# A change to a kernel

A Trainium2 kernel in raw Bass. Each change is traced through the code before it is run; then its result is given, and at the end why.

## The inputs

The reference program's inputs, by name, type and shape:

~~~text
x: float32 [3327, 128]
adj: float32 [3327, 3327]
L0_gnn_W: float32 [128, 128]
L0_gnn_b: float32 [128]
L1_gnn_Wq: float32 [1024, 128]
L1_gnn_Wk: float32 [1024, 128]
L1_gnn_Wv: float32 [1024, 128]
L1_gnn_Wo: float32 [128, 1024]
L2_gnn_W: float32 [128, 128]
L2_gnn_b: float32 [128]
L3_gnn_weight: float32 [128, 128]
L3_gnn_att_src: float32 [1, 128]
L3_gnn_att_dst: float32 [1, 128]
~~~

## The kernel

This version passes the check below. Parts that the changes do not touch are left out, as marked.

~~~python
from contextlib import ExitStack
import concourse.bass as bass
from concourse import mybir
F32 = mybir.dt.float32
F32R = mybir.dt.float32r
ALU = mybir.AluOpType
ACT = mybir.ActivationFunctionType
AX = mybir.AxisListType
P = 128
N = 3327
F = 128
BLOCKS = -(-N // P)
NP = BLOCKS * P
FULL = (BLOCKS - 1) * P
LAST = N - FULL
HALF = BLOCKS // 2
HEADS = 8
BATCHES = 128
QCOLS = HEADS * F
VG = HEADS + 1
SCALE = float(F) ** -0.5
EPS = 1e-5
BANK = 512
SPLITS = 2
PARTS = SPLITS * HEADS
KROWS = SPLITS * PARTS
SCORE_ROWS = KROWS + SPLITS
LOWER = P // 2
GROUPS = NP * P
VROWS = NP + 2
LOAD = 16
PART_BUFS = 4
EDGE_LOADS = 3
# ... lines 34 to 46 stand in the diff
    def __call__(self, ins):
        self.n += 1
        ins.then_inc(self.sem, 1)
        self.eng.wait_ge(self.sem, self.n)
class Memory:
    def __init__(self, nc, stack):
        self.nc, self.stack, self.used = nc, stack, []
        stack.callback(self.clear)
    def clear(self):
        if self.used:
            self.nc.clear_and_free_semaphores(self.used)
            self.nc.all_engine_barrier()
    def sb(self, name, shape, dt=F32):
        return self.stack.enter_context(self.nc.sbuf_tensor(name, list(shape), dt))
    def sem(self, name):
        self.used.append(self.nc.alloc_semaphore(name))
        return self.used[-1]
    def sems(self, name, n):
        return [self.sem(f"{name}{k}") for k in range(n)]
def bcast(ap, n):
    p, a = ap.shape
    return ap.unsqueeze(2).to_broadcast([p, a, n])
def inverse_root(nc, link, root, tmp, value):
    v = nc.vector
    link(v.reciprocal(root, root))
    link(v.tensor_tensor(tmp, root, root, ALU.mult))
    link(v.tensor_tensor(tmp, tmp, value, ALU.mult))
    link(v.tensor_scalar(tmp, tmp, -0.5, 1.5, ALU.mult, ALU.add))
    link(v.tensor_tensor(root, root, tmp, ALU.mult))
def layer_norm(nc, dve, link, x, sq, norm):
    v = nc.vector
    stat, tmp, rstd = norm.stat, norm.tmp, norm.rstd
    link(v.reduce_sum(stat[:, :], x[:, :, :], AX.X))
    link(v.tensor_scalar(stat[:, :], stat[:, :], 1.0 / F, None, ALU.mult))
# ... lines 81 to 86 left out
    v.tensor_tensor(x[:, :, :], x[:, :, :], bcast(rstd[:, :], F), ALU.mult).then_inc(norm.done, 1)
# ... lines 88 to 90 left out
class Norm:
    def __init__(self, mem, name):
        self.stat, self.tmp, self.rstd = (mem.sb(f"{name}_{x}", [P, BLOCKS]) for x in ("stat", "tmp", "rstd"))
        self.var_ready, self.root_ready, self.done = (mem.sem(f"{name}_{x}") for x in (
            "var_ready", "root_ready", "norm_done"))
def setup_phase(nc, keep, x_in, b0, b2, att_src, att_dst, o_rows):
    with ExitStack() as stack:
        mem = Memory(nc, stack)
        tail = mem.sb("o_tail", [VG, P])
        zeroed, ident_made, loaded = mem.sem("zeroed"), mem.sem("ident_made"), mem.sem("setup_loaded")
# ... lines 101 to 114 left out
        def _(sp):
            sp.dma_start(keep.bias0[:, :], b0.partition_broadcast(P)).then_inc(loaded, LOAD)
            sp.dma_start(keep.bias2[:, :], b2.partition_broadcast(P)).then_inc(loaded, LOAD)
            sp.dma_start(keep.att_src[:, :], att_src[0].partition_broadcast(P)).then_inc(loaded, LOAD)
            sp.dma_start(keep.att_dst[:, :], att_dst.rearrange("a f -> f a")).then_inc(loaded, LOAD)
            sp.wait_ge(zeroed, 2)
            sp.dma_start(keep.x[:, 0:BLOCKS - 1, :], x_in[0:FULL].rearrange("(i p) f -> p i f", p=P)
                         ).then_inc(loaded, LOAD)
            sp.dma_start(keep.x[0:LAST, BLOCKS - 1, :], x_in[FULL:N]).then_inc(loaded, LOAD)
            sp.dma_start(o_rows[:, N * P:NP * P], tail[:, :]).then_inc(loaded, LOAD)
            sp.wait_ge(loaded, 7 * LOAD)
def adjacency_phase(nc, keep, adj, adj_t):
    regular = adj[0:FULL].rearrange("(i p) m -> i p m", p=P)
    flat_t = adj_t.rearrange("i p j q -> i p (j q)")
    with ExitStack() as stack:
        mem = Memory(nc, stack)
# ... lines 131 to 134 left out
        loaded = mem.sems("adj_loaded", 2)
        padded, summed = mem.sem("adj_padded"), mem.sem("adj_summed")
        turned = mem.sems("half_turned", 2)
        copied = mem.sems("half_copied", 2)
        stored = mem.sems("adj_stored", 2)
# ... lines 140 to 142 left out
        def _(sp):
            def load(i, b):
                sp.dma_start(nat[b][:, 0:N], regular[i]).then_inc(loaded[b], LOAD)
# ... lines 146 to 148 left out
            def store(i, b):
                for h in range(2):
                    sp.wait_ge(copied[h], i + 1)
                sp.dma_start(flat_t[i], tr[b][:, :]).then_inc(stored[b], LOAD)
            load(0, 0)
            load(1, 1)
            with sp.Fori(0, BLOCKS // 2 - 2) as t:
                for b in range(2):
                    store(2 * t + b, b)
                    free(2 * t + b + 2)
                    load(2 * t + b + 2, b)
            store(BLOCKS - 4, 0)
            free(BLOCKS - 2)
            load(BLOCKS - 2, 0)
            store(BLOCKS - 3, 1)
            free(BLOCKS - 1)
            sp.wait_ge(padded, 3)
            sp.dma_start(nat[1][0:112, 0:N], adj[FULL:FULL + 112]).then_inc(loaded[1], LOAD)
            sp.dma_start(nat[1][112:LAST, 0:N], adj[FULL + 112:N]).then_inc(loaded[1], LOAD)
            store(BLOCKS - 2, 0)
            store(BLOCKS - 1, 1)
            for b in range(2):
                sp.wait_ge(stored[b], LOAD * BLOCKS // 2)
        @block.tensor
        def _(pe):
            def turn(i, b, loads):
                pe.wait_ge(loaded[b], loads)
                for h in range(2):
                    pe.wait_ge(copied[h], i)
                    for j in range(HALF * h, HALF * (h + 1)):
                        col = 2048 * h + P * (j - HALF * h)
                        ins = nc.tensor.transpose(keep.ps[:, col:col + P], nat[b][:, P * j:P * (j + 1)],
                                                  keep.ident[:, :])
                    ins.then_inc(turned[h], 1)
            pe.wait_ge(padded, 2)
            with pe.Fori(0, BLOCKS // 2 - 1) as t:
                for b in range(2):
                    turn(2 * t + b, b, (t + 1) * LOAD)
            turn(BLOCKS - 2, 0, BLOCKS // 2 * LOAD)
            turn(BLOCKS - 1, 1, (BLOCKS // 2 + 1) * LOAD)
        @block.scalar
        def _(act):
            with act.Fori(0, BLOCKS // 2) as t:
                for b in range(2):
                    act.wait_ge(stored[b], t * LOAD)
# ... lines 194 to 203 left out
        def _(dve):
            def row_sum(i, b, loads):
                dve.wait_ge(loaded[b], loads)
# ... lines 207 to 212 left out
            with dve.Fori(0, BLOCKS // 2 - 1) as t:
# ... lines 214 to 229 left out
def gcn_phase(nc, keep, adj_t, weight, deg, bias, inner):
# ... lines 231 to 233 left out
    with ExitStack() as stack:
        mem = Memory(nc, stack)
# ... lines 236 to 244 left out
        loaded, acc_ready = mem.sems(name + "loaded", 2), mem.sems(name + "acc_ready", 2)
        added, scaled, done = mem.sems(name + "added", 2), mem.sems(name + "scaled", 2), mem.sems(name + "done", 2)
        chain = mem.sem(name + "chain")
        ps = keep.ps
        w_col = NP
        acc = [ps[:, BANK * b:BANK * b + F] for b in range(2)]
        block = stack.enter_context(nc.Block())
        @block.sync
        def _(sp):
            sp.dma_start(w[:, :], weight).then_inc(w_loaded, LOAD)
            with sp.Fori(0, BLOCKS // 2) as t:
                for b in range(2):
                    sp.wait_ge(acc_ready[b], t)
                    sp.dma_start(tile[b][:, :, :].rearrange("p j q -> p (j q)"),
                                 flat_t[2 * t + b]).then_inc(loaded[b], LOAD)
        @block.tensor
        def _(pe):
# ... lines 262 to 270 left out
            for i in range(BLOCKS):
                ins = nc.tensor.matmul(ps[:, P * i:P * (i + 1)], x_t[:, i, :], rhs[:, :], start=True, stop=True)
            ins.then_inc(projected, 1)
            pe.wait_ge(z_ready, 1)
            with pe.Fori(0, BLOCKS // 2) as t:
                for b in range(2):
                    pe.wait_ge(loaded[b], (t + 1) * LOAD)
                    pe.wait_ge(added[b], t)
                    for j in range(BLOCKS):
                        ins = nc.tensor.matmul(acc[b], tile[b][:, j, :], z[:, j, :],
                                               start=j == 0, stop=j == BLOCKS - 1)
                    ins.then_inc(acc_ready[b], 1)
        @block.vector
        def _(dve):
# ... lines 285 to 300 left out
            with dve.Fori(0, BLOCKS // 2) as t:
# ... lines 302 to 324 left out
def projection_phase(nc, keep, weights, parts_of, norms_of, v_ext):
    with ExitStack() as stack:
        mem = Memory(nc, stack)
# ... lines 328 to 338 left out
        stored = mem.sems("qk_stored", PART_BUFS)
        v_projected, v_copied, v_stored = mem.sem("v_projected"), mem.sem("v_copied"), mem.sems("v_stored", 2)
        ps = keep.ps
        units = 2 * BLOCKS
        v_groups = [(r, min(r + BANK, NP)) for r in range(0, NP, BANK)]
        per_group = BANK // P
        def slot(u):
            return ps[:, QCOLS * (u % 3):QCOLS * (u % 3 + 1)]
        def part(b, s):
            return parts[b][:, s].rearrange("p h c -> p (h c)").bitcast(F32R)
        def v_bank(h, rows):
            at = BANK * (6 + h % 2)
# ... lines 351 to 357 left out
        def _(sp):
            for n, weight in enumerate(weights):
                sp.dma_start(w[:, n], weight.rearrange("(c h) f -> c h f", h=HEADS)).then_inc(w_loaded, LOAD)
            for u in range(units):
# ... lines 362 to 369 left out
                if g is not None:
                    begin, end = v_groups[g]
# ... lines 372 to 376 left out
                    sp.dma_start(v_ext[lower:P, begin + 1:end + 1], v_rows[g % 2][lower:P, 0:end - begin, :]
                                 ).then_inc(v_stored[g % 2], LOAD)
            for b in range(PART_BUFS):
                sp.wait_ge(stored[b], units // PART_BUFS * 2 * LOAD)
# ... lines 381 to 383 left out
        def _(pe):
            for i in range(BLOCKS):
                ins = nc.tensor.transpose(ps[:, P * i:P * (i + 1)], keep.x[:, i, :], keep.ident[:, :])
            ins.then_inc(x_turned, 1)
            pe.wait_ge(w_loaded, 3 * LOAD)
            pe.wait_ge(x_copied, 3)
            for n in range(3):
                for h in range(HEADS):
                    col = QCOLS * n + P * h
                    ins = nc.tensor.transpose(ps[:, col:col + P], w[:, n, h, :], keep.ident[:, :])
            ins.then_inc(w_turned, 1)
            pe.wait_ge(w_copied, 2)
            for u in range(units):
# ... lines 397 to 399 left out
                for c in range(0, QCOLS, BANK):
                    ins = nc.tensor.matmul(slot(u)[:, c:c + BANK], x_t[:, P * i:P * (i + 1)],
                                           w_t[:, u % 2, c // P:(c + BANK) // P, :].rearrange("p h c -> p (h c)"),
                                           start=True, stop=True)
                ins.then_inc(projected, 1)
                g = v_group_after(u)
                if g is not None:
                    begin, end = v_groups[g]
                    for h in range(HEADS):
                        if HEADS * g + h >= 2:
                            pe.wait_ge(v_copied, HEADS * g + h - 1)
                        nc.tensor.matmul(v_bank(h, end - begin), w_t[:, 2, h, :], x_t[:, begin:end],
                                         start=True, stop=True).then_inc(v_projected, 1)
        @block.scalar
        def _(act):
            act.wait_ge(x_turned, 1)
            nc.scalar.activation(x_t[:, 0:4 * BANK], ps[:, 0:4 * BANK], ACT.Copy).then_inc(x_copied, 1)
# ... lines 417 to 420 left out
            for u in range(units):
                b = u % PART_BUFS
                if u >= PART_BUFS:
                    act.wait_ge(stored[b], u // PART_BUFS * 2 * LOAD)
                act.wait_ge(projected, u + 1)
                nc.scalar.activation(part(b, 0), slot(u), ACT.Copy
# ... lines 427 to 429 left out
                nc.scalar.activation(square[u % 2][:, :, :].rearrange("p h c -> p (h c)"), slot(u), ACT.Square
                                     ).then_inc(squared, 1)
                g = v_group_after(u)
                if g is not None:
                    begin, end = v_groups[g]
                    if g >= 2:
                        act.wait_ge(v_stored[g % 2], 2 * LOAD * (g // 2))
                    for h in range(HEADS):
                        act.wait_ge(v_projected, HEADS * g + h + 1)
                        nc.scalar.activation(v_rows[g % 2][:, 0:end - begin, h], v_bank(h, end - begin), ACT.Copy
# ... lines 440 to 445 left out
        def _(dve):
# ... lines 447 to 449 left out
            v.tensor_copy(x_t[:, 4 * BANK:N], ps[:, 4 * BANK:N]).then_inc(x_copied, 1)
# ... lines 451 to 453 left out
            for u in range(units):
                b = u % PART_BUFS
                if u >= PART_BUFS:
                    dve.wait_ge(stored[b], u // PART_BUFS * 2 * LOAD)
                dve.wait_ge(rounded, u + 1)
                dve.wait_ge(squared, u + 1)
                v.tensor_tensor(part(b, 1), slot(u), part(b, 0), ALU.subtract).then_inc(rested, 1)
                v.reduce_sum(norm[b][:, :], square[u % 2][:, :, :].rearrange("p h c -> p c h"), AX.X
                             ).then_inc(normed, 1)
def by_batch(parts):
    return bass.AP(parts.tensor, 0, [[N, BATCHES], [GROUPS, PARTS], [1, NP]])
def load_k(sp, tile, row, k_d, sem):
    for a in range(SPLITS):
        sp.dma_start(tile[row + PARTS * a:row + PARTS * (a + 1), :], k_d).then_inc(sem, LOAD)
def load_q(sp, tile, row, n, q_d, sem):
    for a in range(KROWS // HEADS):
        s = a // SPLITS
        sp.dma_start(tile[row + HEADS * a:row + HEADS * (a + 1), 0:n], q_d[HEADS * s:HEADS * (s + 1)]).then_inc(sem, LOAD)
K_LOADS, Q_LOADS = SPLITS, KROWS // HEADS
def row_max_phase(nc, keep, adj, k_parts, q_parts, top):
    k_of, q_of = by_batch(k_parts), by_batch(q_parts)
    with ExitStack() as stack:
        mem = Memory(nc, stack)
        nat = mem.sb("max_nat", [P, NP])
        k_tile = [mem.sb(f"max_k{b}", [KROWS, NP]) for b in range(2)]
        q_tile = [mem.sb(f"max_q{b}", [KROWS, P]) for b in range(2)]
        junk = [mem.sb(f"max_junk{b}", [P, BANK]) for b in range(2)]
        segs = [mem.sb(f"max_segs{b}", [P, 8]) for b in range(2)]
        row_top = mem.sb("max_row_top", [P, BLOCKS, BATCHES])
        padded, loaded = mem.sem("max_padded"), mem.sems("max_loaded", 2)
        nat_loaded, nat_scaled = mem.sem("max_nat_loaded"), mem.sem("max_nat_scaled")
        scored, maxed = mem.sems("max_scored", 8), mem.sems("max_maxed", 8)
        topped, top_turned, top_copied = mem.sems("max_topped", 2), mem.sem("max_top_turned"), mem.sem("max_top_copied")
        ps = keep.ps
        pairs = BATCHES // 2
# ... lines 489 to 491 left out
        def _(sp):
            sp.wait_ge(padded, 1)
            with sp.Fori(0, BLOCKS) as i:
                for b in range(2):
                    sp.wait_ge(topped[b], i * pairs)
                sp.dma_start(nat[0:112, 0:N], adj[bass.ds(i * P, 112)]).then_inc(nat_loaded, LOAD)
                sp.dma_start(nat[112:127, 0:N], adj[bass.ds(i * P + 112, 15)]).then_inc(nat_loaded, LOAD)
                last_row = nc.s_assert_within(i * P + (P - 1) - i // (BLOCKS - 1), P - 1, N - 1,
                                              skip_runtime_bounds_check_because="i // 25 is 1 for the last i alone")
                sp.dma_start(nat[127:P, 0:N], adj[bass.ds(last_row, 1)]).then_inc(nat_loaded, LOAD)
                with sp.Fori(0, pairs) as t:
                    for b in range(2):
                        d = 2 * t + b
                        sp.wait_ge(topped[b], i * pairs + t)
                        load_k(sp, k_tile[b], 0, k_of[d], loaded[b])
                        load_q(sp, q_tile[b], 0, P, q_of[d, :, bass.ds(i * P, P)], loaded[b])
        @block.tensor
        def _(pe):
            with pe.Fori(0, BLOCKS) as i:
                with pe.Fori(0, pairs) as t:
                    for b in range(2):
                        pe.wait_ge(loaded[b], (i * pairs + t + 1) * ((K_LOADS + Q_LOADS) * LOAD))
                        for s, (j, n) in enumerate(blocks_of):
                            pe.wait_ge(maxed[s], i * BATCHES + 2 * t + b)
                            nc.tensor.matmul(ps[:, BANK * s:BANK * s + n * P], q_tile[b][:, :].bitcast(F32R),
                                             k_tile[b][:, P * j:P * (j + n)].bitcast(F32R),
                                             start=True, stop=True).then_inc(scored[s], 1)
            for b in range(2):
                pe.wait_ge(topped[b], BLOCKS * pairs)
            for i in range(BLOCKS):
                ins = nc.tensor.transpose(ps[:, P * i:P * (i + 1)], row_top[:, i, :], keep.ident[:, :])
            ins.then_inc(top_turned, 1)
# ... lines 524 to 527 left out
        def _(act):
            act.wait_ge(padded, 1)
            with act.Fori(0, BLOCKS) as i:
                act.wait_ge(nat_loaded, (i + 1) * (3 * LOAD))
                nc.scalar.activation(nat[:, :], nat[:, :], ACT.Copy, scale=2.0 / SCALE).then_inc(nat_scaled, 1)
        @block.vector
        def _(dve):
            v = nc.vector
            with dve.Fori(0, BLOCKS) as i:
                with dve.Fori(0, pairs) as t:
                    for b in range(2):
                        count = i * BATCHES + 2 * t + b
                        ready = count + 1
                        scaled = i + 1
                        for value in (count, ready, scaled):
                            dve.compute_val(value)
                        for s, (j, n) in enumerate(blocks_of):
# ... lines 545 to 548 left out
                            dve.wait_ge(scored[s], ready)
                            if s >= 2:
                                dve.wait_ge(maxed[s - 2], ready)
                            elif s < 2:
                                dve.wait_ge(maxed[6 + s], count)
                            v.tensor_tensor_reduce(
                                out=junk[s % 2][:, 0:cols], in0=ps[:, BANK * s:BANK * s + cols],
                                in1=nat[:, P * j:P * j + cols], scale=1.0, scalar=-3.0e38, op0=ALU.add,
                                op1=ALU.max, accum_out=segs[b][:, s:s + 1]).then_inc(maxed[s], 1)
                        for s in range(8):
                            dve.wait_ge(maxed[s], ready)
# ... lines 560 to 563 left out
def bound_phase(nc, keep, q_norms, k_norms, top, flag):
    with ExitStack() as stack:
        mem = Memory(nc, stack)
# ... lines 567 to 574 left out
        def _(sp):
            sp.dma_start(k_len[:, :], k_norms[0:BATCHES * N].rearrange("(d n) -> d n", n=N)).then_inc(k_loaded, LOAD)
            sp.dma_start(q_len[:, :], q_norms[0:BATCHES * N].rearrange("(d n) -> d n", n=N)).then_inc(q_loaded, LOAD)
# ... lines 578 to 600 left out
        @block.gpsimd
        def _(pool):
            pool.wait_ge(mosts, 2)
            nc.gpsimd.partition_all_reduce(all_most[:, :], most[:, :], P, bass.bass_isa.ReduceOp.max).then_inc(most_known, 1)
def shift_phase(nc, keep, top, q_shift):
    with ExitStack() as stack:
        mem = Memory(nc, stack)
        part = [mem.sb(f"s_part{s}", [P, NP]) for s in range(SPLITS)]
        rounded, rested, stored = mem.sem("s_rounded"), mem.sem("s_rested"), mem.sem("s_stored")
        block = stack.enter_context(nc.Block())
        @block.sync
        def _(sp):
            sp.wait_ge(rounded, 1)
            sp.dma_start(q_shift[0], part[0][:, :]).then_inc(stored, LOAD)
            sp.wait_ge(rested, 1)
            sp.dma_start(q_shift[1], part[1][:, :]).then_inc(stored, LOAD)
            sp.wait_ge(stored, SPLITS * LOAD)
        @block.vector
        def _(dve):
            v = nc.vector
            v.tensor_scalar(part[0][:, :].bitcast(F32R), top[:, :], -1.0, None, ALU.mult).then_inc(rounded, 1)
            dve.wait_ge(rounded, 1)
            v.scalar_tensor_tensor(out=part[1][:, :].bitcast(F32R), in0=top[:, :], scalar=-1.0,
                                   in1=part[0][:, :].bitcast(F32R), op0=ALU.mult, op1=ALU.subtract).then_inc(rested, 1)
def attention_phase(nc, keep, group, pool_blocks, adj_t, k_parts, q_parts, q_shift, v_ext, o_rows):
    first, chunks, nb = group
    width = nb * P
    acc_cols = nb * 32
    k_of, q_of = by_batch(k_parts), by_batch(q_parts)
    v_of = bass.AP(v_ext.tensor, VROWS * VG + (BATCHES - 1) * BLOCKS * VG,
                   [[(VROWS - BLOCKS) * VG, BATCHES], [VROWS * VG, P], [1, VG * BLOCKS]])
    o_of = bass.AP(o_rows.tensor, 0, [[N, BATCHES], [GROUPS, VG], [1, NP]])
    shift_of = q_shift.rearrange("s d n -> d s n")
# ... lines 634 to 639 stand in the diff
    pool_rank = [sum(by_pool[:j]) for j in range(BLOCKS)]
# ... lines 641 to 659 stand in the diff
        mem = Memory(nc, stack)
        adj_c = mem.sb(name + "adj", [P, BLOCKS, width])
# ... lines 662 to 682 stand in the diff
            b, j = divmod(k, BLOCKS)
            return (b * n_sets + set_of[j]) % ring
# ... lines 685 to 800 stand in the diff
                for k in range(units):
                    b, j = divmod(k, BLOCKS)
                    batch = (c * turns + t) * 2 + b
                    if by_pool[j]:
                        if factors and b == 0:
# ... lines 806 to 818 stand in the diff
                    turn(c, t, False)
        @block.gpsimd
        def _(pool):
            for b in range(2):
                nc.gpsimd.memset(k_tile[b][:, :], 1.0).then_inc(cleared, 1)
            if n_pool:
                with pool.Fori(0, chunks) as c:
                    with pool.Fori(0, turns) as t:
                        for k in range(units):
                            b, j = divmod(k, BLOCKS)
                            if by_pool[j]:
                                if b == 0:
                                    pool.wait_ge(factored, c * n_pool + (pool_rank[j] + 1))
                                pool.wait_ge(scores_exped, ((c * turns + t) * 2 + b) * n_pool + (pool_rank[j] + 1))
                                nc.gpsimd.tensor_tensor(flat(k), flat(k), adj_c[:, j, :],
                                                        ALU.mult).then_inc(multiplied, 1)
        @block.vector
        def _(dve):
            v = nc.vector
# ... lines 838 to 844 stand in the diff
                    for k in range(units):
                        b, j = divmod(k, BLOCKS)
                        batch = (c * turns + t) * 2 + b
# ... lines 848 to 862 stand in the diff
    with ExitStack() as stack:
        mem = Memory(nc, stack)
        w = mem.sb("wo", [P, P, HEADS])
        w_t = mem.sb("wo_t", [P, HEADS, F])
        o = [mem.sb(f"o_rows{b}", [P, VG, P]) for b in range(2)]
        inv = [mem.sb(f"o_inv{b}", [P, P]) for b in range(2)]
        o_t = [mem.sb(f"o_t{b}", [P, HEADS, P]) for b in range(2)]
        sq = mem.sb("wo_sq", [P, BLOCKS, F])
        norm = Norm(mem, "wo")
        w_loaded, w_turned, w_copied = mem.sem("wo_loaded"), mem.sem("wo_turned"), mem.sem("wo_copied")
        loaded, inverted, scaled = mem.sems("o_loaded", 2), mem.sems("o_inverted", 2), mem.sems("o_scaled", 2)
        turned, copied = mem.sems("o_turned", 2), mem.sems("o_copied", 2)
        projected, added = mem.sems("o_projected", 2), mem.sems("o_added", 2)
        chain = mem.sem("wo_chain")
        ps = keep.ps
        block = stack.enter_context(nc.Block())
        @block.sync
        def _(sp):
            sp.dma_start(w[:, :, :].rearrange("p c h -> p (c h)"), wo).then_inc(w_loaded, LOAD)
            with sp.Fori(0, BLOCKS // 2) as t:
                for b in range(2):
                    sp.wait_ge(turned[b], t)
                    sp.dma_start(o[b][:, :, :], rows[2 * t + b]).then_inc(loaded[b], LOAD)
        @block.tensor
        def _(pe):
            pe.wait_ge(w_loaded, LOAD)
            for h in range(HEADS):
                ins = nc.tensor.transpose(ps[:, P * h:P * (h + 1)], w[:, :, h], keep.ident[:, :])
            ins.then_inc(w_turned, 1)
            pe.wait_ge(w_copied, 1)
            with pe.Fori(0, BLOCKS // 2) as t:
                for b in range(2):
                    pe.wait_ge(scaled[b], t + 1)
                    pe.wait_ge(copied[b], t)
                    for h in range(HEADS):
                        at = QCOLS * b + P * h
                        ins = nc.tensor.transpose(ps[:, at:at + P], o[b][:, h, :], keep.ident[:, :])
                    ins.then_inc(turned[b], 1)
                for b in range(2):
                    pe.wait_ge(copied[b], t + 1)
                    pe.wait_ge(added[b], t)
                    at = BANK * (4 + b)
                    for h in range(HEADS):
                        ins = nc.tensor.matmul(ps[:, at:at + F], o_t[b][:, h, :], w_t[:, h, :],
                                               start=h == 0, stop=h == HEADS - 1)
                    ins.then_inc(projected[b], 1)
        @block.scalar
        def _(act):
            act.wait_ge(w_copied, 1)
            with act.Fori(0, BLOCKS // 2) as t:
# ... lines 913 to 919 left out
        def _(dve):
# ... lines 921 to 923 left out
            with dve.Fori(0, BLOCKS // 2) as t:
                for b in range(2):
                    dve.wait_ge(loaded[b], (t + 1) * LOAD)
# ... lines 927 to 931 left out
                for b in range(2):
                    x_i = x[:, bass.ds(2 * t + b, 1), :].rearrange("p a f -> p (a f)")
                    dve.wait_ge(projected[b], t + 1)
                    v.tensor_tensor(x_i, ps[:, BANK * (4 + b):BANK * (4 + b) + F], x_i, ALU.add).then_inc(added[b], 1)
            for b in range(2):
                dve.wait_ge(added[b], BLOCKS // 2)
            layer_norm(nc, dve, Chain(dve, chain), x, sq, norm)
def edge_phase(nc, keep, adj, weight, out):
    regular = adj[0:FULL].rearrange("(i p) m -> i p m", p=P)
    x = keep.x
    with ExitStack() as stack:
        mem = Memory(nc, stack)
# ... lines 944 to 953 left out
        both = [mem.sb(f"e_both{b}", [P, NP]) for b in range(2)]
        sq = both[0][:, :].rearrange("p (i f) -> p i f", f=F)
# ... lines 956 to 966 left out
        loaded = mem.sems("e_loaded", EDGE_LOADS)
# ... lines 968 to 973 left out
        ps = keep.ps
        w_ps = by_dst_ps = ps[:, 7 * BANK:7 * BANK + P]
        half = 4 * BANK
        rows_of = [P] * (BLOCKS - 1) + [LAST]
        block = stack.enter_context(nc.Block())
        @block.sync
        def _(sp):
            sp.dma_start(w[:, :], weight).then_inc(w_loaded, LOAD)
            for i in range(BLOCKS):
# ... lines 983 to 985 left out
                if i < BLOCKS - 1:
                    sp.dma_start(nat[b][:, 0:N], regular[i]).then_inc(loaded[b], LOAD)
                else:
                    sp.dma_start(nat[b][0:112, 0:N], adj[FULL:FULL + 112]).then_inc(loaded[b], LOAD)
                    sp.dma_start(nat[b][112:LAST, 0:N], adj[FULL + 112:N]).then_inc(loaded[b], LOAD)
            sp.wait_ge(norm.done, 1)
# ... lines 992 to 997 left out
        def _(pe):
            for i in range(BLOCKS):
                ins = nc.tensor.transpose(ps[:, P * i:P * (i + 1)], x[:, i, :], keep.ident[:, :])
            ins.then_inc(x_turned, 1)
# ... lines 1002 to 1007 left out
            for i in range(BLOCKS):
                ins = nc.tensor.matmul(ps[:, P * i:P * (i + 1)], x_t[:, P * i:P * (i + 1)], w_t[:, :],
                                       start=True, stop=True)
            ins.then_inc(h_done, 1)
            pe.wait_ge(w_copied, 2)
            pe.wait_ge(h_copied, 2)
            for at in range(0, NP, BANK):
                end = min(at + BANK, NP)
                ins = nc.tensor.matmul(ps[:, at:end], by_dst[:, :], x_t[:, at:end], start=True, stop=True)
            ins.then_inc(dst_done, 1)
            pe.wait_ge(dst_copied, 1)
            pe.wait_ge(padded, EDGE_LOADS + 2)
            for i in range(BLOCKS):
                rows, begin, end = rows_of[i], i == 0, i == BLOCKS - 1
                pe.wait_ge(tau_ready, i + 1)
                for lo, to in ((0, 7 * BANK - NP), (7 * BANK - NP, DEN_COLS)):
                    for g in range(4):
                        ins = nc.tensor.matmul(ps[32 * g:32 * (g + 1), NP + lo:NP + to], ones[0:rows, :],
                                               tau[i % 2][0:rows, DEN_COLS * g + lo:DEN_COLS * g + to],
                                               start=begin, stop=end, skip_group_check=True)
                ins.then_inc(summed, 1)
                pe.wait_ge(both_ready, i + 1)
                for at in range(0, NP, BANK):
                    to = min(at + BANK, NP)
                    ins = nc.tensor.matmul(ps[:, at:to], h[0:rows, i, :], both[i % 2][0:rows, at:to],
                                           start=begin and to < NP, stop=end, skip_group_check=True)
                ins.then_inc(weighed, 1)
            pe.wait_ge(z_copied, 2)
            pe.wait_ge(den_copied, 1)
            for i in range(BLOCKS):
                ins = nc.tensor.transpose(ps[:, P * i:P * (i + 1)], z_t[:, P * i:P * (i + 1)], keep.ident[:, :])
            ins.then_inc(z_turned, 1)
# ... lines 1040 to 1042 left out
            for k in range(rest // P):
                ins = nc.tensor.matmul(ps[:, NP + k + 1:NP + k + 2], den_of[:, P * k:P * (k + 1)], keep.ones[:, :],
                                       start=True, stop=True)
            ins.then_inc(den_turned, 1)
        @block.scalar
        def _(act):
            a = nc.scalar
            act.wait_ge(x_turned, 1)
            a.activation(x_t[:, 0:half], ps[:, 0:half], ACT.Copy).then_inc(x_copied, 1)
            act.wait_ge(h_done, 1)
            flat_h = h[:, :, :].rearrange("p i f -> p (i f)")
            a.activation(flat_h[:, 0:half], ps[:, 0:half], ACT.Copy).then_inc(h_copied, 1)
# ... lines 1055 to 1058 left out
            for i in range(BLOCKS):
# ... lines 1060 to 1063 left out
                a.activation(edge[i % 2][:, :], edge[i % 2][:, :], ACT.Exp, bias=low_src[:, i:i + 1],
                             scale=1.0 - LEAK).then_inc(exped, 1)
            act.wait_ge(weighed, BLOCKS)
            a.activation(z_t[:, 0:half], ps[:, 0:half], ACT.Copy).then_inc(z_copied, 1)
# ... lines 1068 to 1075 left out
        def _(dve):
# ... lines 1077 to 1080 left out
            v.tensor_copy(x_t[:, half:NP], ps[:, half:NP]).then_inc(x_copied, 1)
# ... lines 1082 to 1087 left out
            v.tensor_copy(flat_h[:, half:NP], ps[:, half:NP]).then_inc(h_copied, 1)
# ... lines 1089 to 1096 left out
            for i in range(BLOCKS):
                b, rows = i % 2, rows_of[i]
# ... lines 1099 to 1101 left out
                dve.wait_ge(loaded[i % EDGE_LOADS], loads[i % EDGE_LOADS])
# ... lines 1103 to 1108 left out
                v.tensor_tensor(both[b][0:rows, :], tau[b][0:rows, :], nat_i[0:rows, :], ALU.mult).then_inc(both_ready, 1)
# ... lines 1110 to 1115 left out
            v.tensor_copy(z_t[:, half:NP], ps[:, half:NP]).then_inc(z_copied, 1)
            v.tensor_copy(den_rows[:, :], ps[:, NP:8 * BANK]).then_inc(den_copied, 1)
            dve.wait_ge(den_turned, 1)
            turned = ps[:, NP:8 * BANK].rearrange("p (k c) -> p c k", c=P)[:, 0:P:32, :]
# ... lines 1120 to 1126 left out
class Kept:
    def __init__(self, mem):
        self.ps = mem.stack.enter_context(mem.nc.psum_tensor("ps", [P, 8 * BANK], F32))
# ... lines 1130 to 1170 left out
def kernel(**inputs):
# ... lines 1172 to 1176 left out
    for name in INPUTS:
        a = np.ascontiguousarray(inputs[name])
        arrays["in_" + name] = a
        args.append(nc.dram_tensor("in_" + name, a.shape, mybir.dt.from_np(a.dtype), kind="ExternalInput").ap())
    args.append(nc.dram_tensor("out", (N, F), F32, kind="ExternalOutput").ap())
# ... lines 1182 to 1184 left out
~~~

## The check

Each version is built for the chip and then run in the instruction-level simulator with its race detector on. The run must end, and the outputs must be finite and agree with the reference within bounds. A version can fail by a data race, a semaphore race, a deadlock, NaN or inf, wrong values, a read of memory that it has not written, or a refusal by the build. The simulator fills memory that was never written with NaN and refuses most reads of bytes that still belong to an earlier tile. The race detector takes semaphore waits and drains, with what follows from them, as order. Queue order serves between TensorE's matmuls and transposes, except in the row-tile case below; on another engine it does not order a compute instruction's write after an earlier compute instruction's read, whatever the distance. It also counts as data races, when nothing orders them, two engines on one PSUM bank and 32-partition quadrant, reads included; two matmuls from different row tiles of one tiling mode into one bank and quadrant; and two Pool instructions in which different Q7 cores both read or both write the same 16 partitions, the cores being counted from each operand's start partition. A wait on an engine's compute instruction covers its earlier compute instructions. Most reads of SBUF or PSUM bytes last written under another tensor's name are refused, padding included.

## Change 1, to the kernel above

~~~diff
--- before.py
+++ after.py
@@ -34,13 +34,14 @@
 DEN_COLS = 6 * P
 LEAK = 0.2
 CHUNK_GROUPS = ((0, 2, 7), (14, 2, 6))
-SBUFS = 3
+DVE_SLOTS = 2
 ADJ_PARTS = ((0, 7), (7, 13), (13, 19), (19, BLOCKS))
 FINISH_AT = 9
-POOL_LAG = 4
 HIGH, BOUND, ADJ_BOUND = 30.0, 40.0, 5.0
 ROUND = 1.0001
-POOL_BLOCKS = (1, 4, 7, 10, 13, 17, 20, 23)
+POOL_BLOCKS = (0, 3, 6, 9, 13, 16, 19, 22)
+SETS = ((1, 2), (4, 5), (7, 8), (10, 11, 12), (14, 15), (17, 18), (20, 21), (23, 24, 25))
+RING = 4
 class Chain:
     def __init__(self, eng, sem):
         self.eng, self.sem, self.n = eng, sem, 0
@@ -634,6 +635,7 @@
     name = f"a{first}_{len(pool_blocks)}_"
     turns = BATCHES // 2
     units = 2 * BLOCKS
+    pairs = chunks * turns
     by_pool = [j in pool_blocks for j in range(BLOCKS)]
     n_pool = len(pool_blocks)
     n_dve = BLOCKS - n_pool
@@ -641,19 +643,26 @@
     dve_rank = [j - pool_rank[j] for j in range(BLOCKS)]
     rows_of = [P] * (BLOCKS - 1) + [LAST]
     if n_pool:
-        alone = [(j,) for j in range(BLOCKS) if not any(abs(j - p) <= 1 for p in pool_blocks)]
-        sets = sorted([(p - 1, p + 1) for p in pool_blocks] + alone)
+        sets, ring, pool_slots = SETS, RING, 4
+        dve_ahead, pool_ahead, set_lag, pool_lag = 4, 1, 5, 7
     else:
-        sets = [(j, j + 1) for j in range(0, BLOCKS, 2)]
+        sets, ring, pool_slots = [(j, j + 1) for j in range(0, BLOCKS, 2)], 2, 0
+        dve_ahead, pool_ahead, set_lag, pool_lag = 2, 0, 0, 0
     n_sets = len(sets)
     part_of = [n for n, (begin, end) in enumerate(ADJ_PARTS) for _ in range(begin, end)]
     set_of = {j: n for n, js in enumerate(sets) for j in js}
-    ahead_by, ring, pool_slots = (4, 4, 4) if n_pool else (2, 2, 0)
+    set_size = [max(len(js) for js in sets[n::ring]) for n in range(ring)]
     def weighed_at(k):
         b, j = divmod(k, BLOCKS)
-        return b * BLOCKS + (min(j + POOL_LAG, BLOCKS - 1) if by_pool[j] else sets[set_of[j]][-1])
-    weigh_at = [[k for k in range(units) if weighed_at(k) == at] for at in range(units)]
-    first_weighed, *_, last_weighed = (k for ks in weigh_at[:BLOCKS] for k in ks)
+        return k + pool_lag if by_pool[j] else b * BLOCKS + sets[set_of[j]][-1] + set_lag
+    def scored_at(k):
+        return k - (pool_ahead if by_pool[k % BLOCKS] else dve_ahead)
+    score_at = [[k for k in range(2 * units) if scored_at(k) == at] for at in range(units)]
+    scored_first = [k for k in range(BLOCKS) if scored_at(k) < 0]
+    weigh_at = [[k for k in range(-units, units) if weighed_at(k) == at] for at in range(2 * units)]
+    in_order = [k for ks in weigh_at for k in ks if 0 <= k < BLOCKS]
+    first_weighed, last_weighed = in_order[0], in_order[-1]
+    first_scored = min(range(BLOCKS), key=lambda j: (scored_at(j), j))
     half = width // 2
     tiles = [(LOWER, BANK, half), (0, 0, 0)]
     with ExitStack() as stack:
@@ -662,21 +671,23 @@
         k_tile = [mem.sb(f"{name}k{b}", [P, NP]) for b in range(2)]
         q_tile = [mem.sb(f"{name}q{b}", [P, half]) for b in range(2)]
         v_tile = [mem.sb(f"{name}v{b}", [P, BLOCKS, VG]) for b in range(2)]
-        dve_ring = mem.sb(name + "probs", [P, ring, 2, nb, P])
+        dve_ring = [mem.sb(f"{name}probs{n}", [P, set_size[n], nb, P]) for n in range(ring)]
         pool_ring = [mem.sb(f"{name}pool_probs{b}", [P, nb, P]) for b in range(pool_slots)]
         o_tile = [mem.sb(f"{name}o{b}", [P, acc_cols]) for b in range(2)]
         adj_loaded = mem.sems(name + "adj_loaded", len(ADJ_PARTS))
-        loaded, cleared = mem.sems(name + "loaded", 2), mem.sem(name + "cleared")
-        factored, scores_ready, added, sums_exped, scores_exped, multiplied, batch_summed = (mem.sem(name + x) for x in (
-            "factored", "scores_ready", "added", "sums_exped", "scores_exped", "multiplied", "batch_summed"))
+        loaded, v_loaded, cleared = mem.sems(name + "loaded", 2), mem.sems(name + "v_loaded", 2), mem.sem(name + "cleared")
+        scores_ready = mem.sems(name + "scores_ready", 2)
+        factored, added, sums_exped, scores_exped, multiplied, batch_summed = (mem.sem(name + x) for x in (
+            "factored", "added", "sums_exped", "scores_exped", "multiplied", "batch_summed"))
         acc_read, stored = mem.sem(name + "acc_read"), mem.sem(name + "stored")
         ps = keep.ps
-        per_load = (len(tiles) * (K_LOADS + Q_LOADS + 1) + 1) * LOAD
+        per_load = len(tiles) * (K_LOADS + Q_LOADS + 1) * LOAD
         per_store = 4 * LOAD
-        acc = [ps[:, BANK * (2 * SBUFS + b):BANK * (2 * SBUFS + b) + acc_cols] for b in range(2)]
+        acc = [ps[:, BANK * (6 + b):BANK * (6 + b) + acc_cols] for b in range(2)]
+        def score_place(j):
+            return 2 * BANK * (DVE_SLOTS if by_pool[j] else dve_rank[j] % DVE_SLOTS)
         def score(j):
-            at = 2 * BANK * (j % SBUFS)
-            return ps[:, at:at + 2 * BANK].rearrange("p (b c) -> p b c", b=2)[:, :, 0:half]
+            return ps[:, score_place(j):score_place(j) + 2 * BANK].rearrange("p (b c) -> p b c", b=2)[:, :, 0:half]
         def halves(flat):
             return flat.rearrange("p (b c) -> p b c", b=2)
         def set_slot(k):
@@ -685,116 +696,138 @@
         def probs(k):
             b, j = divmod(k, BLOCKS)
             return pool_ring[(b * n_pool + pool_rank[j]) % pool_slots] if by_pool[j] else \
-                dve_ring[:, set_slot(k), sets[set_of[j]].index(j)]
+                dve_ring[set_slot(k)][:, sets[set_of[j]].index(j)]
         def flat(k):
             return probs(k)[:, :, :].rearrange("p i q -> p (i q)")
         block = stack.enter_context(nc.Block())
         @block.sync
         def _(sp):
-            def load(d, v_at, b, at):
+            def load(d, b, at):
                 for row, _, begin in tiles:
                     cols = bass.ds(at + begin, half)
                     load_k(sp, k_tile[b], row, k_of[d], loaded[b])
                     load_q(sp, q_tile[b], row, half, q_of[d, :, cols], loaded[b])
                     sp.dma_start(q_tile[b][row + KROWS:row + SCORE_ROWS, :], shift_of[d, :, cols]
                                  ).then_inc(loaded[b], LOAD)
-                sp.dma_start(v_tile[b][:, :, :].rearrange("p j h -> p (j h)"), v_of[v_at]).then_inc(loaded[b], LOAD)
+            def load_v(v_at, b):
+                sp.dma_start(v_tile[b][:, :, :].rearrange("p j h -> p (j h)"), v_of[v_at]).then_inc(v_loaded[b], LOAD)
             def load_adj(c, part):
                 begin, end = ADJ_PARTS[part]
                 for i in range(nb):
                     sp.dma_start(adj_c[:, begin:end, P * i:P * (i + 1)],
                                  adj_t[first + c * nb + i][:, begin:end, :]).then_inc(adj_loaded[part], LOAD)
+            def all_scored(batches):
+                sp.wait_ge(scores_ready[False], batches * n_dve)
+                if n_pool:
+                    sp.wait_ge(scores_ready[True], batches * n_pool)
             def store(ready, d, b, at):
                 sp.wait_ge(acc_read, ready)
                 for g in range(4):
                     sp.dma_start(o_of[d, :, bass.ds(at + acc_cols * g, acc_cols)], o_tile[b][32 * g:32 * g + VG, :]
                                  ).then_inc(stored, LOAD)
             sp.wait_ge(cleared, 3)
-            with sp.Fori(0, chunks) as c:
+            at = first * P
+            load_adj(0, 0)
+            load(0, 0, at)
+            load_v(BATCHES - 1, 0)
+            for part in range(1, len(ADJ_PARTS)):
+                load_adj(0, part)
+            load(1, 1, at)
+            load_v(BATCHES - 2, 1)
+            for c in range(chunks):
                 at = (first + c * nb) * P
                 done = c * BATCHES
-                stores = done * per_store
-                for value in (at, done, stores, done * n_dve, done * n_pool):
-                    sp.compute_val(value)
-                sp.wait_ge(added, done * n_dve)
-                sp.wait_ge(multiplied, done * n_pool)
-                load_adj(c, 0)
-                sp.wait_ge(batch_summed, done)
-                sp.wait_ge(stored, stores)
-                load(0, BATCHES - 1, 0, at)
-                for part in range(1, len(ADJ_PARTS)):
-                    load_adj(c, part)
-                load(1, BATCHES - 2, 1, at)
                 with sp.Fori(0, turns - 1) as t:
                     for b in range(2):
                         d = 2 * t + b
-                        stores, used, ready = (done + d) * per_store, done + d + 1, done + c + d + 2
+                        stores, used, ready = (done + d) * per_store, done + d + 1, done + d + 2
                         v_at = (BATCHES - 3 - b) - 2 * t
-                        for value in (stores, used, ready, v_at):
+                        for value in (stores, used, ready, used * n_dve, used * n_pool, v_at):
                             sp.compute_val(value)
                         sp.wait_ge(stored, stores)
+                        all_scored(used)
+                        load(d + 2, b, at)
                         sp.wait_ge(batch_summed, used)
-                        load(d + 2, v_at, b, at)
+                        load_v(v_at, b)
                         store(ready, d, b, at)
-                for b in range(2):
-                    d = BATCHES - 2 + b
-                    stores, ready = (done + d) * per_store, done + c + d + 2
-                    for value in (stores, ready):
-                        sp.compute_val(value)
-                    sp.wait_ge(stored, stores)
-                    store(ready, d, b, at)
+                done = (c + 1) * BATCHES
+                more = c + 1 < chunks
+                then = at + width
+                if more:
+                    all_scored(done - 1)
+                    load(0, 0, then)
+                    sp.wait_ge(batch_summed, done - 1)
+                    load_v(BATCHES - 1, 0)
+                    for part, (begin, end) in enumerate(ADJ_PARTS):
+                        sp.wait_ge(added, (done - 1) * n_dve + dve_rank[end - 1] + (not by_pool[end - 1]))
+                        if n_pool:
+                            sp.wait_ge(multiplied, (done - 1) * n_pool + pool_rank[end - 1] + by_pool[end - 1])
+                        load_adj(c + 1, part)
+                sp.wait_ge(stored, (done - 2) * per_store)
+                store(done, BATCHES - 2, 0, at)
+                if more:
+                    all_scored(done)
+                    load(1, 1, then)
+                    sp.wait_ge(batch_summed, done)
+                    load_v(BATCHES - 2, 1)
+                sp.wait_ge(stored, (done - 1) * per_store)
+                store(done + 1, BATCHES - 1, 1, at)
             sp.wait_ge(stored, chunks * BATCHES * per_store)
         @block.tensor
         def _(pe):
-            def scores(k, batch):
-                b, j = k // BLOCKS, k % BLOCKS
-                before, of = (j - SBUFS, b) if j >= SBUFS else (BLOCKS - 1 - (BLOCKS - 1 - j) % SBUFS, b - 1)
-                if of >= 0:
-                    if by_pool[before]:
-                        pe.wait_ge(scores_exped, (batch + of) * n_pool + (pool_rank[before] + 1))
-                    else:
-                        pe.wait_ge(added, (batch + of) * n_dve + (dve_rank[before] + 1))
-                slot, kt, qt = 2 * BANK * (j % SBUFS), k_tile[b % 2], q_tile[b % 2]
+            def scores(k, batch, pair, begun):
+                of, j = divmod(k, BLOCKS)
+                b = of % 2
+                if j == first_scored:
+                    pe.wait_ge(loaded[b], (pair + of // 2 + 1) * per_load)
+                if by_pool[j]:
+                    if begun or of or pool_rank[j]:
+                        pe.wait_ge(scores_exped, (batch + of) * n_pool + pool_rank[j])
+                elif begun or of or dve_rank[j] >= DVE_SLOTS:
+                    pe.wait_ge(added, (batch + of) * n_dve + (dve_rank[j] + 1 - DVE_SLOTS))
+                place = score_place(j)
                 for row, bank, _ in tiles:
-                    ins = nc.tensor.matmul(ps[:, slot + bank:slot + bank + half],
-                                           kt[row:row + SCORE_ROWS, P * j:P * (j + 1)].bitcast(F32R),
-                                           qt[row:row + SCORE_ROWS, :].bitcast(F32R),
+                    ins = nc.tensor.matmul(ps[:, place + bank:place + bank + half],
+                                           k_tile[b][row:row + SCORE_ROWS, P * j:P * (j + 1)].bitcast(F32R),
+                                           q_tile[b][row:row + SCORE_ROWS, :].bitcast(F32R),
                                            start=True, stop=True)
-                ins.then_inc(scores_ready, 1)
-            def weigh(k, batch, c):
-                b, j = divmod(k, BLOCKS)
+                ins.then_inc(scores_ready[by_pool[j]], 1)
+            def weigh(k, batch, pair):
+                of, j = divmod(k, BLOCKS)
+                b = of % 2
                 if by_pool[j]:
-                    pe.wait_ge(multiplied, (batch + b) * n_pool + (pool_rank[j] + 1))
+                    pe.wait_ge(multiplied, (batch + of) * n_pool + (pool_rank[j] + 1))
                 else:
-                    pe.wait_ge(sums_exped, (batch + b) * n_sets + (set_of[j] + 1))
+                    pe.wait_ge(sums_exped, (batch + of) * n_sets + (set_of[j] + 1))
                 if j == first_weighed:
-                    pe.wait_ge(acc_read, batch + c + b)
-                p = flat(k)[0:rows_of[j], :]
+                    pe.wait_ge(v_loaded[b], (pair + of // 2 + 1) * LOAD)
+                    pe.wait_ge(acc_read, batch + of)
+                p = flat(k % units)[0:rows_of[j], :]
                 for g in range(4):
                     ins = nc.tensor.matmul(acc[b][32 * g:32 * g + VG, :], v_tile[b][0:rows_of[j], j, :],
                                            p[:, acc_cols * g:acc_cols * (g + 1)],
                                            start=j == first_weighed, stop=j == last_weighed)
                 if j == last_weighed:
                     ins.then_inc(batch_summed, 1)
-            def turn(batch, pair, c, final):
+            def turn(pair, begun, final):
+                batch = pair * 2
                 for k in range(units):
-                    ahead = k + ahead_by
-                    if ahead < units or not final:
-                        if ahead == BLOCKS:
-                            pe.wait_ge(loaded[1], (pair + 1) * per_load)
-                        if ahead == units:
-                            pe.wait_ge(loaded[0], (pair + 2) * per_load)
-                        scores(ahead, batch)
+                    for u in score_at[k]:
+                        if u < units or not final:
+                            scores(u, batch, pair, begun)
                     for u in weigh_at[k]:
-                        weigh(u, batch, c)
+                        if begun or u >= 0:
+                            weigh(u, batch, pair)
             pe.wait_ge(cleared, 3)
-            with pe.Fori(0, chunks) as c:
-                pe.wait_ge(loaded[0], (c * turns + 1) * per_load)
-                for k in range(ahead_by):
-                    scores(k, c * BATCHES)
-                with pe.Fori(0, turns - 1) as t:
-                    turn((c * turns + t) * 2, c * turns + t, c, False)
-                turn(c * BATCHES + (BATCHES - 2), c * turns + (turns - 1), c, True)
+            for k in scored_first:
+                scores(k, 0, 0, False)
+            turn(0, False, False)
+            with pe.Fori(1, pairs - 1) as pair:
+                turn(pair, True, False)
+            turn(pairs - 1, True, True)
+            for left in weigh_at[units:]:
+                for u in left:
+                    weigh(u, 2 * (pairs - 1), pairs - 1)
         @block.scalar
         def _(act):
             def turn(c, t, factors):
@@ -806,13 +839,13 @@
                             act.wait_ge(adj_loaded[part_of[j]], (c + 1) * (nb * LOAD))
                             nc.scalar.activation(adj_c[:, j, :], adj_c[:, j, :], ACT.Exp, scale=2.0
                                                  ).then_inc(factored, 1)
-                        act.wait_ge(scores_ready, batch * BLOCKS + (j + 1))
+                        act.wait_ge(scores_ready[True], batch * n_pool + (pool_rank[j] + 1))
                         nc.scalar.activation(halves(flat(k)), score(j), ACT.Exp,
                                              scale=SCALE).then_inc(scores_exped, 1)
                     elif j == sets[set_of[j]][-1]:
                         act.wait_ge(added, batch * n_dve + (dve_rank[j] + 1))
-                        both = dve_ring[:, set_slot(k), 0:len(sets[set_of[j]])].rearrange("p s i q -> p (s i q)")
-                        nc.scalar.activation(both, both, ACT.Exp, scale=2.0).then_inc(sums_exped, 1)
+                        sums = dve_ring[set_slot(k)][:, 0:len(sets[set_of[j]])].rearrange("p s i q -> p (s i q)")
+                        nc.scalar.activation(sums, sums, ACT.Exp, scale=2.0).then_inc(sums_exped, 1)
             with act.Fori(0, chunks) as c:
                 turn(c, 0, True)
                 with act.Fori(1, turns) as t:
@@ -838,7 +871,7 @@
             def finish(b, batch):
                 dve.wait_ge(batch_summed, batch)
                 v.tensor_copy(o_tile[b][:, :], acc[b]).then_inc(acc_read, 1)
-            v.memset(ps[:, BANK * 2 * SBUFS:], 1.0).then_inc(cleared, 1)
+            v.memset(ps[:, BANK * 6:], 1.0).then_inc(cleared, 1)
             dve.wait_ge(cleared, 3)
             with dve.Fori(0, chunks) as c:
                 with dve.Fori(0, turns) as t:
@@ -848,15 +881,15 @@
                         if b == 0 and (j == 0 or part_of[j] > part_of[j - 1]):
                             dve.wait_ge(adj_loaded[part_of[j]], (c + 1) * (nb * LOAD))
                         if not by_pool[j]:
-                            dve.wait_ge(scores_ready, batch * BLOCKS + (j + 1))
+                            dve.wait_ge(scores_ready[False], batch * n_dve + (dve_rank[j] + 1))
                             v.scalar_tensor_tensor(
                                 out=halves(flat(k)), in0=score(j), scalar=SCALE / 2, in1=halves(adj_c[:, j, :]),
                                 op0=ALU.mult, op1=ALU.add
                             ).then_inc(added, 1)
                         if j == FINISH_AT:
                             finish(1 - b, batch)
-                dve.wait_ge(stored, ((c + 1) * BATCHES - 2) * per_store)
-                finish(1, (c + 1) * BATCHES)
+            dve.wait_ge(stored, (chunks * BATCHES - 2) * per_store)
+            finish(1, chunks * BATCHES)
 def output_phase(nc, keep, wo, o_rows):
     x = keep.x
     rows = o_rows.rearrange("h (i r c) -> i r h c", r=P, c=P)
~~~

### Trace

1. The hunks in order:
- Constants: `SBUFS` and `POOL_LAG` go, and `DVE_SLOTS = 2`, a new `POOL_BLOCKS`, `SETS` and `RING = 4` come.
- Schedule tables: `dve_ahead, pool_ahead, set_lag, pool_lag` are 4, 1, 5, 7 with pool blocks and 2, 0, 0, 0 without. `scored_at`, `score_at`, `scored_first`, `in_order` and `first_scored` are new.
- Buffers and semaphores: `dve_ring` becomes one tensor per slot. `v_loaded` is split from `loaded`, and `scores_ready` is split by class.
- PSUM: banks 0 to 3 hold DVE scores, banks 4 and 5 pool scores, banks 6 and 7 the accumulators.
- SP: chunk loop unrolled, reloads prefetched, V loads separate.
- PE: one pipeline over all pairs, with a prologue `scored_first` and a drain.
- ACT and DVE: new `scores_ready` counts. DVE's last `finish` moves out of the chunk loop.

2. Sets and ring. With pool blocks 0,3,6,9,13,16,19,22 there are 18 DVE blocks, and `SETS` lists exactly those in 8 sets. `set_size` is [2,2,2,3], and the three-element sets are numbers 3 and 7, both slot 3. The index fits. The ring grows from 8 to 9 slots of 3584 bytes, a small growth.

3. Is a DVE ring slot rewritten before its weighing? DVE writes after `scores_ready[False]` for the unit, and a wait on a PE instruction covers the earlier ones. A set ending at e is weighed at step e+5, and the next occupant starting at f is scored at step f-4, which must be later.
- Set (1,2): step 7, next f=14 at step 10.
- Set (7,8): 13, next 20 at 16.
- Set (10,11,12): 17, next 23 at 19.
- Set (20,21): 26, next 33 at 29.
- Set (23,24,25): 30, next 36 at 32.
All are ordered.

4. Pool ring of 4: weighed at k+7, reuser scored at its k-1.
- 0 then 13: 7 against 12.
- 9 then 22: 16 against 21.
- 22 then 35: 29 against 34.
ACT writes only after `scores_ready[True]` of the reuser. This closes.

5. PSUM score places. A DVE unit waits for `added >= (batch + of) * n_dve + (dve_rank[j] + 1 - DVE_SLOTS)`, the count after the unit two earlier. With 18 DVE blocks, rank parity continues over a batch end. A pool unit waits for `scores_exped` of the preceding pool unit, the last reader of banks 4 and 5. In the fallback, 26 blocks also keep parity. DVE and ACT no longer read the same score banks.

6. Accumulators. DVE's finish during batch n brings `acc_read` to n+1 and reads batch n-1. `weigh` of batch n waits for n, so batch n-2, the previous user of that bank, has been read. Store `ready = done + d + 2` for batch done+d matches. For negative units, k=-1 gives of=-1, b=1, which is right.

7. Score order in steady state. Step `at` scores DVE unit at+4 and pool unit at+1. For the second batch: 27 at step 23, 28 at 24, 26 at 25. For the next pair: 53 at step 49, 54 at 50, 52 at 51. So block 1 comes first in every such batch. `first_scored = min(range(BLOCKS), key=lambda j: (scored_at(j), j))` compares scored_at(0) = -1, scored_at(1) = -3, scored_at(2) = -2 and gives 1. The loaded wait attached to block 1 therefore precedes blocks 2 and 0 there.

8. Does the prologue keep that order? `scored_first = [k for k in range(BLOCKS) if scored_at(k) < 0]` walks k in ascending order. Block 0 has -1, block 1 has -3, block 2 has -2, block 3 (pool) has 2, and block 4 has 0. The list is [0, 1, 2]. The loop is `for k in scored_first: scores(k, 0, 0, False)`, so the first call has j=0.

9. Tracing `scores(0, 0, 0, False)`: of=0, b=0, j=0. `if j == first_scored` is 0 == 1, false, so no wait on `loaded[0]`. `by_pool[0]` is true, and `begun or of or pool_rank[j]` is 0, so no wait on `scores_exped` either. The matmuls then read `k_tile[0][64:98, 0:128]` and `q_tile[0][64:98, :]`, then rows 0:34.

10. Could another wait cover it? Before the loop PE has only `pe.wait_ge(cleared, 3)`, met by two memsets of `k_tile` on Pool and one PSUM memset on DVE. SP passes the same `sp.wait_ge(cleared, 3)` and only then issues `load_adj(0, 0)` and `load(0, 0, at)`, which write those k and q bytes. The removed line `pe.wait_ge(loaded[0], (c * turns + 1) * per_load)` was the order here. The new wait comes one call later, at block 1, after the matmuls of block 0 have been issued. DMA writes and PE reads of `k_tile[0]` and `q_tile[0]` are unordered both ways. The Trainium skill's DMA page says that only the full completion count means landed data, and no count is awaited.

11. What would the read find? `k_tile` holds 1.0 from the memset. `q_tile` has no printed earlier write, so the early read may also meet unwritten or older bytes. That is a second face of the same missing wait. The fallback has `dve_ahead` 2 for all blocks, `first_scored` 0 and prologue [0, 1], so it is sound.

12. Remaining places. K and Q reload: `all_scored(used)` requires both classes' counts before SP overwrites the tile. V reload waits for `batch_summed`. The adjacency reload waits for `added` and `multiplied` of the last batch: for part 0, end-1=6 is a pool block, giving dve_rank 4 and pool rank 2+1, all of blocks 0 to 6. SP reloads adjacency before the store that needs the finish in the next chunk's block 9, so no cycle shows.

13. Weighing. Steady state closes on queue order and counts; the prologue does not. Block 0's matmul in the pool variant reads tiles that SP's loads are writing, with no ordering on any schedule. The detector's likely report is a data race on `q_tile[0]` or `k_tile[0]`. A refusal of an unwritten read, or NaN, is the next likeliest form.

Verdict before the run: it fails with a data race (chance of passing: 4 in 100).

### Result

The version read memory that it had not written, or went out of bounds.

~~~text
RuntimeError: Attempt to read data for sbuf tensor a14_8_q0 (id: 96) accessed memory that's potentially conflicting with
  - v_rows1 (line 61, 
~~~

## Trying a fix

Steps 8 to 11 found it: `a14_8_q0` (id 96) is `q_tile[0]` of the pool variant, read before its load, over bytes of `v_rows1`. Line 61 is the allocation in `Memory.sb`; the list is cut. Separately, chunk-end loads precede the `stored` waits that protect `o_tile`.

~~~diff
--- before.py
+++ after.py
@@ -659,5 +659,5 @@
         return k - (pool_ahead if by_pool[k % BLOCKS] else dve_ahead)
     score_at = [[k for k in range(2 * units) if scored_at(k) == at] for at in range(units)]
-    scored_first = [k for k in range(BLOCKS) if scored_at(k) < 0]
+    scored_first = sorted((k for k in range(BLOCKS) if scored_at(k) < 0), key=lambda k: (scored_at(k), k))
     weigh_at = [[k for k in range(-units, units) if weighed_at(k) == at] for at in range(2 * units)]
     in_order = [k for ks in weigh_at for k in ks if 0 <= k < BLOCKS]
@@ -754,4 +754,5 @@
                 more = c + 1 < chunks
                 then = at + width
+                sp.wait_ge(stored, (done - 2) * per_store)
                 if more:
                     all_scored(done - 1)
@@ -764,6 +765,6 @@
                             sp.wait_ge(multiplied, (done - 1) * n_pool + pool_rank[end - 1] + by_pool[end - 1])
                         load_adj(c + 1, part)
-                sp.wait_ge(stored, (done - 2) * per_store)
                 store(done, BATCHES - 2, 0, at)
+                sp.wait_ge(stored, (done - 1) * per_store)
                 if more:
                     all_scored(done)
@@ -771,5 +772,4 @@
                     sp.wait_ge(batch_summed, done)
                     load_v(BATCHES - 2, 1)
-                sp.wait_ge(stored, (done - 1) * per_store)
                 store(done + 1, BATCHES - 1, 1, at)
             sp.wait_ge(stored, chunks * BATCHES * per_store)
~~~

The prologue becomes 1, 2, 0, so block 1's wait on `loaded[0]` precedes every read. The moved waits put stores of batches `done - 3` and `done - 2` before the loads that admit the `finish` calls overwriting their `o_tile`, a race the first fault hid. Those stores need only `acc_read` up to `done`, reached in the last old batch, so no cycle arises. Space is unchanged; a race elsewhere in the long pipeline remains the main risk. Chance of passing: 85 in 100.

The patched version passed the check.

The run confirms the sorted prologue; it was not run on a chip. That the moved `stored` waits cured "a race the first fault hid" is unproven. SP issues each store before those loads, and within a ring a later packet's write follows an earlier packet's read, though nothing is ordered across engines. Each 9-row store likely uses only engines that the later 16-row K loads use too, so the moved waits likely add more order than needed. The `14` in the reported name is the second entry of `CHUNK_GROUPS`; the lines that call the groups are left out, so why that group is named is not shown.

## Why change 1 failed

A wait that hangs on one unit protects only the matmuls issued behind it. Before the change, `pe.wait_ge(loaded[0], (c * turns + 1) * per_load)` stood ahead of every prologue score, so their order did not matter. The statement of the check supplies the rule that refuses bytes last written under another tensor's name.

A chip would be harmed too (not run): the Trainium skill's DMA page says data has landed only at the full count, so block 0 of the first batch could be scored from stale bytes.

The trace in hindsight. Steps 7 to 10 found the cause and their numbers recount correctly. Step 13 went wrong in ranking: "The detector's likely report is a data race on `q_tile[0]` or `k_tile[0]`". It put the race ahead of the stale read, although step 11 had noted that "`q_tile` has no printed earlier write".

The printed code favours the read. PE and SP both pass `cleared` at 3. SP then issues `load_adj(0, 0)` and the first `load_k` copies before `load_q`. PE goes straight to its matmul, so the read is likely to meet unloaded bytes, and the check refuses them there.

Step 11 called this "a second face of the same missing wait", which is right, and it should have been ranked first. The patched version has neither face.

To carry over. When a load wait hangs on the one unit meant to be issued first, list the prologue's real issue order beside the steady order. If a read escapes the wait, check whether anything wrote the tile earlier: if not, a refused stale read or NaN may come before any race report.
